# A change to a kernel

A Trainium2 kernel in raw Bass. Each change is traced through the code before it is run; then its result is given, and at the end why.

## The inputs

From the reference program:

~~~python
kernel_name = 'mk_gnn_ffn_d2_gnn_r8_6fffb8'
~~~

The reference program's inputs, by name, type and shape:

~~~text
x: float32 [6250, 256]
src: int32 [106250]
dst: int32 [106250]
edge_weight1: float32 [106250, 1]
L0_gnn_Wq: float32 [256, 256]
L0_gnn_Wk: float32 [256, 256]
L0_gnn_Wv: float32 [256, 256]
L0_gnn_Wp: float32 [256, 256]
L0_gnn_bp: float32 [256]
L0_gnn_ln1_g: float32 [256]
L0_gnn_ln1_b: float32 [256]
L0_gnn_ln2_g: float32 [256]
L0_gnn_ln2_b: float32 [256]
L0_gnn_W1: float32 [256, 1024]
L0_gnn_b1: float32 [1024]
L0_gnn_W2: float32 [1024, 256]
L0_gnn_b2: float32 [256]
L0_ffn_attention_mask: float32 [8, 1, 1, 512]
L0_ffn_wr: float32 [256, 1]
L0_ffn_br: float32 [1]
L0_ffn_w1: float32 [256, 1024]
L0_ffn_b1: float32 [1024]
L0_ffn_w2: float32 [1024, 256]
L0_ffn_b2: float32 [256]
L1_gnn_W: float32 [256, 256]
L1_gnn_a_src: float32 [8, 32]
L1_gnn_a_dst: float32 [8, 32]
L1_gnn_gamma: float32 [256]
L1_gnn_beta: float32 [256]
L1_ffn_router_w: float32 [8, 256]
L1_ffn_w1: float32 [8, 682, 256]
L1_ffn_w2: float32 [8, 256, 682]
L1_ffn_w3: float32 [8, 682, 256]
~~~

## The kernel

This version passes the check below. Parts that the changes do not touch are left out, as marked.

~~~python
from contextlib import ExitStack
import concourse.bass as bass
from concourse import mybir
F32 = mybir.dt.float32
I32 = mybir.dt.int32
BF16 = mybir.dt.bfloat16
ALU = mybir.AluOpType
ACT = mybir.ActivationFunctionType
AX = mybir.AxisListType
P = 128
N = 6250
D = 256
H = 8
# ... lines 14 to 17 left out
BLOCKS = 50
# ... lines 19 to 27 left out
DST_PAD = 1 << 20
NO_LANE = 200.0
BIG = 1.0e30
NEG = -1.0e38
U = 8
HALVES = -(-(EDGE_TILES + LAST_BLOCK) // U)
AGG = D + H
HC = HD + 1
CH = 16
QU = 4
SLOTS = 4
# ... lines 39 to 45 stand in the diff
KEEP = 3124
KEPT_BLOCKS = 2 * -(-KEEP // (2 * P))
EXPERTS = 8
EH = 682
MAX_TILES = (2 * N) // P + EXPERTS
EC = -(-EH // P)
EHALF = EH // 2
assert HALVES * U == CHUNKS_OF * CH
assert NPAD - N >= P and STEPS >= HALVES * U >= EDGE_TILES + LAST_BLOCK and HALVES % 2 == 0 and KEEP == int(0.5 * N) - 1
class Phase:
    def __init__(self, nc, name):
# ... lines 57 to 65 left out
    def sb(self, name, shape, dt=F32):
        return self.ctx.enter_context(self.nc.sbuf_tensor(f"{self.name}_{name}", shape, dt))
    def ps(self, name, shape, dt=F32):
        return self.ctx.enter_context(self.nc.psum_tensor(f"{self.name}_{name}", shape, dt))
    def sem(self, name):
        sem = self.ctx.enter_context(self.nc.semaphore(f"{self.name}_{name}"))
        self.sems.append(sem.num)
        return sem
# ... lines 74 to 77 left out
class Chain:
    def __init__(self, eng, sem):
        self.eng, self.sem, self.n = eng, sem, 0
    def after(self, ins):
        self.n += 1
        ins.then_inc(self.sem, 1)
        self.eng.wait_ge(self.sem, self.n)
        return ins
def step_tables(nc, g):
    with Phase(nc, "tab") as m:
# ... lines 88 to 118 left out
        ps_e = m.ps("ps_e", [P, 512])
        ps_r = [m.ps(f"ps_r{i}", [P, 512]) for i in range(2)]
        ps_t = [m.ps(f"ps_t{i}", [P, 512]) for i in range(3)]
        s_in, s_iota, s_set, s_cmp, s_pe, s_idx = (m.sem(x) for x in ("in", "iota", "set", "cmp", "pe", "idx"))
        s_v, s_cols, s_copied, s_side, s_part, s_rows, s_stored = (
# ... lines 124 to 152 left out
        def _(pool):
# ... lines 154 to 157 left out
            for w in range(WINDOWS):
                idx = bass.IndirectOffsetOnAxis(tile_idx[:, w:w + 1], 0)
# ... lines 160 to 194 left out
        def _(v):
            ch = Chain(v, s_v)
# ... lines 197 to 213 left out
            ch.after(nc.vector.tensor_tensor(blk[:], step_pw[:], tile_f[:], ALU.subtract))
            ch.after(nc.vector.tensor_scalar(blk[:], blk[:], float(LAST_BLOCK), float(-P), ALU.min, ALU.mult))
            v.wait_ge(s_pe, 2)
            nc.vector.tensor_copy(e_row[0:1, 0:512], ps_r[0][0:1, 0:512]).then_inc(s_v, 1)
            ch.n += 1
            ch.after(nc.vector.tensor_copy(e_row[0:1, 512:STEPS], ps_r[1][0:1, 0:STEPS - 512]))
            ch.after(nc.vector.tensor_tensor(b_row[:], step_row[0:1, :], e_row[:], ALU.subtract))
# ... lines 221 to 230 left out
            nc.vector.tensor_copy(g.step_same[:, 0:512], ps_r[0][:]).then_inc(s_v, 1)
            nc.vector.tensor_copy(g.step_same[:, 512:STEPS], ps_r[1][:, 0:STEPS - 512]).then_inc(s_v, 1)
# ... lines 233 to 235 left out
            nc.vector.tensor_copy(rows_b[:, 2], lane[:]).then_inc(s_v, 1)
# ... lines 237 to 254 left out
            for i in range(2):
                ch.after(nc.vector.tensor_reduce(keep[:, i], by_step[i], AX.X, ALU.min))
# ... lines 257 to 273 left out
def attend_edges(nc, g, qa):
    quarters, count = CH // QU, CHUNKS_OF
    groups = RING1 // QU
    with Phase(nc, "attend") as m:
        ring = m.sb("ring", [P, RING1, 2 * D])
# ... lines 279 to 281 left out
        sel_t, sel = m.sb("sel_t", [P, 2, QU, P]), m.sb("sel", [P, 2, QU, P])
        prod, dots = m.sb("prod", [P, QU, D]), m.sb("dots", [P, CH, H])
        score = m.sb("score", [P, H, CH])
        runs = m.sb("runs", [P, 2, P])
        fwd, most, less = m.sb("fwd", [P, P]), m.sb("most", [P, P]), m.sb("less", [P, P])
        prob_t, prob = m.sb("prob_t", [P, P]), m.sb("prob", [P, 2, H, CH])
        c_in, c_back, so_far = m.sb("c_in", [P, P]), m.sb("c_back", [P, P + 1]), m.sb("so_far", [1, H])
        carry = m.sb("carry", [P, 2])
        top, drop, grown = m.sb("top", [1, H]), m.sb("drop", [1, H]), m.sb("grown", [1, H])
        shrink = m.sb("shrink", [P, H])
        msg = m.sb("msg", [P, 2, QU, AGG])
        ps_gt = m.ps("ps_gt", [P, QU, P])
        ps_tp = m.ps("ps_tp", [P, 512])
        ps_q = [m.ps(f"ps_q{i}", [P, 2, D]) for i in range(QBANKS)]
        ps_c = m.ps("ps_c", [P, 32])
        ps_agg = [m.ps(f"ps_agg{i}", [P, 512]) for i in range(SUM_BANKS)]
# ... lines 298 to 302 left out
        s_off, s_rs, s_score, s_turned, s_runs, s_row, s_v, s_carry, s_less = (
            m.sem(k) for k in ("off", "rs", "score", "turned", "runs", "row", "v", "carry", "less"))
# ... lines 305 to 308 left out
        landed = m.sems_of_pool("row", groups)
# ... lines 310 to 313 left out
        V_OPS, LOADS, SET_OPS, PAIRS_DVE = 7, 11, 4, (CH - QU) // 2
        @block.sync
        def _(sp):
            sp.wait_ge(s_made, 2)
            def features(n):
                if n >= 2:
                    sp.wait_ge(s_gt, (n - 1) * quarters)
                sp.dma_start(feat[0:FEATS, n % 2], g.feat[:, n * CH:(n + 1) * CH, :].rearrange("f s e -> f (s e)")).then_inc(s_feat[n % 2], 16)
            def run_rows(n):
                r = n % 2
                if n >= 2:
                    sp.wait_ge(s_small, n - 1)
                    sp.wait_ge(s_less, n - 1)
# ... lines 327 to 366 left out
        def _(pe):
# ... lines 368 to 375 left out
            def query(c, pair, blocks):
                q, k = pair // 2, c * (CH // 2) + pair
                if pair % 2 == 0:
                    pe.wait_ge(s_rt, c * quarters + q + 1)
                if k >= QBANKS:
                    pe.wait_ge(s_prod, k - QBANKS + 1)
                for i in range(2):
                    u = pair * 2 + i
                    ins = nc.tensor.matmul(ps_q[k % QBANKS][:, i, :], sel_t[:, q % 2, u % QU, :],
                                           queries[:, bass.ds(blocks[u % U], 1), :].rearrange("p b d -> p (b d)"), start=True, stop=True)
                ins.then_inc(s_q, 1)
            def add_up(b, *steps):
                for u in steps:
                    q, i = u // QU, b * CH + u
                    if u % QU == 0:
                        pe.wait_ge(s_rs, b * quarters + q + 1)
                        pe.wait_ge(s_den, b * quarters + q + 1)
# ... lines 393 to 400 left out
            def turned_scores(a):
                pe.wait_ge(s_score, a + 1)
                if a >= 1:
                    pe.wait_ge(s_weights, a)
                nc.tensor.transpose(score_t, score[:].rearrange("p h u -> p (h u)"), g.ident[:]).then_inc(s_turned, 1)
            def row(a):
                pe.wait_ge(s_runs, a * 2 + 2)
                nc.tensor.matmul(by_head(tails)[:, :, 1:CH], runs[:, 0, P - 1:P], by_head(g.ident[:])[:, :, 0:CH - 1], start=True, stop=True)
                nc.tensor.matmul(tails_last, runs[:, 0, P - 1:P], g.ident[:, CH - 1:P:CH], start=True, stop=True)
                nc.tensor.transpose(heads, runs[:, 1, 0:1], g.ident[:]).then_inc(s_row, 1)
            def ends(a):
                pe.wait_ge(s_ends, a * 2 + 2)
                nc.tensor.matmul(carries[:, 0:8], c_in[:], g.ident[:, 0:8], start=True, stop=True)
                nc.tensor.matmul(carries[:, 8:16], c_back[:, 1:P + 1], g.ident[:, 0:8], start=True, stop=True).then_inc(s_carry, 1)
# ... lines 415 to 417 left out
            def at_node(a):
                pe.wait_ge(s_small, a + 1)
                pe.wait_ge(s_rs, a * quarters + 1)
# ... lines 421 to 423 left out
            pe.wait_ge(s_set, SET_OPS)
# ... lines 425 to 430 left out
            def turn(c, a, b, ahead):
# ... lines 432 to 447 left out
                if c is not None:
                    blocks = blocks_of(c, 1)
# ... lines 450 to 468 left out
                if c is not None:
                    query(c, 7, blocks)
# ... lines 471 to 495 left out
        def _(act):
            def one_hot_t(c, q):
                k = c * quarters + q
# ... lines 499 to 501 left out
                nc.scalar.activation(sel_t[:, q % 2], ps_gt[:], ACT.Relu, bias=1.0, scale=-1.0).then_inc(s_rt, 1)
            def one_hot(b, q):
                k = b * quarters + q
                if k >= 2:
                    act.wait_ge(s_agg, (k - 1) * QU)
                for u in range(QU):
                    step = k * QU + u
                    ins = nc.scalar.activation(sel[:, q % 2, u, :], g.lane[:], ACT.Square, bias=g.step_dst[:, step:step + 1], scale=-1.0)
                ins.then_inc(s_off, 1)
                act.wait_ge(s_off, k + 1)
                nc.scalar.activation(sel[:, q % 2], sel[:, q % 2], ACT.Relu, bias=1.0, scale=-1.0).then_inc(s_rs, 1)
            def denominators(b, q):
                k = b * quarters + q
# ... lines 515 to 518 left out
            def exps(a):
# ... lines 520 to 523 left out
                act.wait_ge(s_less, a + 1)
                nc.scalar.activation(prob_t[:], less[:], ACT.Exp).then_inc(s_prob_t, 1)
# ... lines 526 to 570 left out
        def _(v):
# ... lines 572 to 576 left out
            assert ch.n == SET_OPS
            nc.vector.memset(keep[:], NEG).then_inc(s_made, 1)
            v.wait_ge(s_made, 2)
            def done(a, op):
                v.wait_ge(s_v, a * V_OPS + op)
            def product(c, pair):
# ... lines 583 to 590 left out
                nc.vector.tensor_tensor(prod[:, at:at + 2, :], ps_q[k % QBANKS][:], ring[:, first:first + 2, 0:D], ALU.mult).then_inc(s_prod, 1)
            def dot(c, q):
                v.wait_ge(s_prod, c * (CH // 2) + q * 2 + 2)
                if q == 0 and c >= 1:
                    v.wait_ge(s_score, c)
                nc.vector.tensor_reduce(dots[:, q * QU:(q + 1) * QU, :].rearrange("p u h -> p (u h)"),
                                        prod[:].rearrange("p u (h d) -> p (u h) d", h=H), AX.X, ALU.add).then_inc(s_red, 1)
            def score_of(a):
                v.wait_ge(s_red, (a + 1) * quarters)
                if a >= 1:
                    v.wait_ge(s_turned, a)
                nc.vector.scalar_tensor_tensor(score[:].rearrange("p h u -> p u h"), dots[:], float(HD) ** -0.5,
                                               g.step_bias[:, a * CH:(a + 1) * CH].unsqueeze(2).to_broadcast([P, CH, H]),
                                               ALU.mult, ALU.add).then_inc(s_score, 1)
            def tails_of(a):
                v.wait_ge(s_turned, a + 1)
                v.wait_ge(s_rows[a % 2], (a // 2 + 1) * (16 * LOADS))
                nc.vector.tensor_tensor_scan(runs[:, 0], mask[:, a % 2, 0:P], score_t, NEG, ALU.add, ALU.max).then_inc(s_runs, 1)
            def heads_of(a):
                nc.vector.tensor_tensor_scan(runs[:, 1, ::-1], mask[:, a % 2, P:0:-1], score_t[:, ::-1], NEG,
                                             ALU.add, ALU.max).then_inc(s_runs, 1)
            def before(a):
                v.wait_ge(s_row, a + 1)
                if a >= 1:
                    done(a - 1, 3)
                nc.vector.tensor_copy(tails[:, 0:P:CH], so_far[:]).then_inc(s_v, 1)
# ... lines 617 to 622 left out
            def top_of(a):
                v.wait_ge(s_ends, a * 2 + 2)
                nc.vector.tensor_tensor(top[:], so_far[:], c_back[0:1, 0:P:CH], ALU.max).then_inc(s_v, 1)
            def drop_of(a):
                done(a, 2)
                nc.vector.tensor_tensor(drop[:], so_far[:], top[:], ALU.subtract).then_inc(s_drop, 1)
            def after(a):
                v.wait_ge(s_drop, a + 1)
                nc.vector.scalar_tensor_tensor(so_far[:], c_in[0:1, CH - 1:P:CH], keep_on[0:1, a % 2, CH - 1:CH], tails_last,
                                               ALU.add, ALU.max).then_inc(s_v, 1)
            def carry_of(a):
                v.wait_ge(s_carry, a + 1)
                nc.vector.tensor_copy(carry[:], carries[:, 0:16:8]).then_inc(s_v, 1)
            def forward(a):
                done(a, 4)
                nc.vector.tensor_tensor_scan(fwd[:], mask[:, a % 2, 0:P], score_t, carry[:, 0:1], ALU.add, ALU.max).then_inc(s_v, 1)
            def backward(a):
                done(a, 5)
                nc.vector.tensor_tensor_scan(most[:, ::-1], mask[:, a % 2, P:0:-1], fwd[:, ::-1], carry[:, 1:2],
                                             ALU.add, ALU.max).then_inc(s_v, 1)
            def minus_max(a):
# ... lines 644 to 646 left out
                nc.vector.tensor_tensor(less[:], score_t, most[:], ALU.subtract).then_inc(s_less, 1)
# ... lines 648 to 652 left out
            def rescale(b, at):
# ... lines 654 to 657 left out
                nc.vector.scalar_tensor_tensor(heads_at, shrinks.unsqueeze(2).to_broadcast([P, H, HC]), 1.0, heads_at,
                                               ALU.add, ALU.mult).then_inc(s_v, 1)
            def messages(b, pair):
# ... lines 661 to 663 left out
                if pair % 2 == 0 and b * quarters + q >= 2:
                    v.wait_ge(s_agg, (b * quarters + q - 1) * QU)
                nc.vector.tensor_tensor(msg[:, q % 2, u % QU:u % QU + 2].rearrange("p u (h c) -> p u h c", c=HC)[:, :, :, 0:HD],
                                        ring[:, first:first + 2, D:2 * D].rearrange("p u (h d) -> p u h d", h=H),
                                        prob[:, b % 2].rearrange("p h u -> p u h")[:, u:u + 2, :].unsqueeze(3)
                                        .to_broadcast([P, 2, H, HD]), ALU.mult).then_inc(s_msg, 1)
            def add(b, at, *steps):
                for u in steps:
                    i = b * CH + u
                    v.wait_ge(s_agg, i + 1)
                    if u == 0:
                        done(b, V_OPS)
                    else:
                        v.wait_ge(s_add, i)
                    nc.vector.scalar_tensor_tensor(at[u % U], at[u % U], g.step_same[:, i:i + 1], ps_agg[i % SUM_BANKS][:, 0:AGG],
                                                   ALU.mult, ALU.add).then_inc(s_add, 1)
            def rows_of(b, half):
                return [qa[:, 0:BLOCKS, :][:, bass.ds(x, 1), :].rearrange("p a d -> p (a d)")
                        for x in step_range(nc, g, mybir.EngineType.DVE, b * CH + half * U, U)]
            def of(x, op, *rest):
                if x is not None:
                    op(x, *rest)
            def turn(c, a, b):
                at = rows_of(b, 0) if b is not None else [None] * U
# ... lines 688 to 724 left out
                at = rows_of(b, 1) if b is not None else [None] * U
# ... lines 726 to 736 left out
            turn(0, None, None)
            turn(1, 0, None)
            for i in range(1, count - 1):
                turn(i + 1, i, i - 1)
            turn(None, count - 1, count - 2)
            turn(None, None, count - 1)
            v.wait_ge(s_add, count * CH)
def edges(nc, g, acc, dst_vals):
    slots, quarters, count = SLOTS, CH // QU, CHUNKS_OF
    with Phase(nc, g.next_name("edge")) as m:
        ring = m.sb("ring", [P, slots, CH, AGG])
# ... lines 748 to 758 stand in the diff
        prob_t, prob = m.sb("prob_t", [P, P]), m.sb("prob", [P, 2, H, CH])
        c_in, c_back, so_far = m.sb("c_in", [P, P]), m.sb("c_back", [P, P + 1]), m.sb("so_far", [1, H])
        carry = m.sb("carry", [P, 2])
        top, drop, grown = m.sb("top", [1, H]), m.sb("drop", [1, H]), m.sb("grown", [1, H])
        shrink = m.sb("shrink", [P, H])
# ... lines 764 to 778 stand in the diff
        s_in = [m.sem(f"in{i}") for i in range(slots)]
# ... lines 780 to 786 stand in the diff
            for n in range(count):
                r = n % slots
                if n >= slots:
                    sp.wait_ge(s_gt, (n - slots + 1) * quarters)
                    sp.wait_ge(s_small, n - slots + 1)
                sp.dma_start(feat[0:FEATS, r], g.feat[:, n * CH:(n + 1) * CH, :].rearrange("f s e -> f (s e)")).then_inc(s_in[r], 16)
                for h in range(H):
                    sp.dma_start(mask[h * CH:(h + 1) * CH, r], g.run_starts[n * CH:(n + 1) * CH, :]).then_inc(s_in[r], 16)
                for k in range(2):
                    sp.dma_start(keep[:, r, k, :, 1 - k:CH - k], g.keeps[k:k + 1, n * CH:(n + 1) * CH - 1].unsqueeze(1)
                                 .to_broadcast([1, H, CH - 1])).then_inc(s_in[r], 16)
                sp.dma_start(keep_on[:, r], g.keeps[0:1, n * CH:(n + 1) * CH]).then_inc(s_in[r], 16)
        @block.gpsimd
        def _(pool):
            for n in range(count):
                if n == 1:
                    pool.wait_ge(s_gt, 2)
                if n == 2:
                    pool.wait_ge(s_sd, quarters)
                if n == 3:
                    pool.wait_ge(s_turned, 1)
                for u in range(CH):
                    step = n * CH + u
                    if n >= slots:
                        pool.wait_ge(s_agg, step - slots * CH + 1)
                    nc.gpsimd.indirect_dma_start(ring[:, n % slots, u, :], None, g.head_rows,
                                                 bass.IndirectOffsetOnAxis(g.step_src[:, step:step + 1], 0)
                                                 ).then_inc(landed[n % slots], 16)
        @block.tensor
        def _(pe):
            def place_t(c, q):
                k = c * quarters + q
                if q == 0:
                    pe.wait_ge(s_in[c % slots], (c // slots + 1) * (16 * LOADS))
                if k >= 1:
                    pe.wait_ge(s_rt, k)
# ... lines 823 to 834 stand in the diff
                for u in steps:
                    q, i = u // QU, b * CH + u
                    if u % QU == 0:
                        pe.wait_ge(s_rs, b * quarters + q + 1)
                        pe.wait_ge(s_den, b * quarters + q + 1)
                    pe.wait_ge(s_msg, i + 1)
                    if i >= BANKS:
                        pe.wait_ge(s_add, i - BANKS + 1)
                    nc.tensor.matmul(ps_agg[i % BANKS][:, 0:AGG], sel[:, q % 2, u % QU, :], msg[:, q % 2, u % QU, :],
                                     start=True, stop=True).then_inc(s_agg, 1)
            def turned_scores(a):
                pe.wait_ge(s_score, a + 1)
                if a >= 1:
                    pe.wait_ge(s_weights, a)
                nc.tensor.transpose(score_t, score[:].rearrange("p h u -> p (h u)"), g.ident[:]).then_inc(s_turned, 1)
            def row(a):
                pe.wait_ge(s_runs, a * 2 + 2)
                nc.tensor.matmul(by_head(tails)[:, :, 1:CH], runs[:, 0, P - 1:P], by_head(g.ident[:])[:, :, 0:CH - 1], start=True, stop=True)
                nc.tensor.matmul(tails_last, runs[:, 0, P - 1:P], g.ident[:, CH - 1:P:CH], start=True, stop=True)
                nc.tensor.transpose(heads, runs[:, 1, 0:1], g.ident[:]).then_inc(s_row, 1)
            def ends(a):
                pe.wait_ge(s_ends, a * 2 + 2)
                nc.tensor.matmul(carries[:, 0:8], c_in[:], g.ident[:, 0:8], start=True, stop=True)
                nc.tensor.matmul(carries[:, 8:16], c_back[:, 1:P + 1], g.ident[:, 0:8], start=True, stop=True).then_inc(s_carry, 1)
# ... lines 859 to 861 left out
            def shrinks_of(a):
                pe.wait_ge(s_small, a + 1)
                pe.wait_ge(s_rs, a * quarters + 1)
                nc.tensor.matmul(shrinks, sel[:, 0, 0, :], shrink[:], start=True, stop=True).then_inc(s_shrink, 1)
            def blocks_of(c, half):
                return step_range(nc, g, mybir.EngineType.PE, c * CH + half * U, U)
            pe.wait_ge(s_set, SET_OPS)
            pe.wait_ge(s_made, 3)
            for half in range(2):
                blocks = blocks_of(0, half)
                for q in (2 * half, 2 * half + 1):
                    place_t(0, q)
                    at_node(0, q, blocks)
            place_t(1, 0)
            ahead = blocks_of(1, 0)
            def turn(c, a, b, ahead):
# ... lines 878 to 892 left out
                if a is not None:
                    row(a)
                if b is not None:
                    add_up(b, 6, 7)
                if c is not None:
                    blocks = blocks_of(c, 1)
# ... lines 899 to 902 left out
                if c is not None:
                    at_node(c, 2, blocks)
# ... lines 905 to 907 left out
                if c is not None:
                    at_node(c, 3, blocks)
# ... lines 910 to 928 left out
        def _(act):
            def one_hot_t(c, q):
                k = c * quarters + q
                act.wait_ge(s_gt, k + 1)
                if k >= 2:
                    act.wait_ge(s_sd, k - 1)
                nc.scalar.activation(sel_t[:, q % 2], ps_gt[:], ACT.Relu, bias=1.0, scale=-1.0).then_inc(s_rt, 1)
            def one_hot(b, q):
                k = b * quarters + q
                if k >= 2:
                    act.wait_ge(s_agg, (k - 1) * QU)
                for u in range(QU):
                    step = k * QU + u
                    ins = nc.scalar.activation(sel[:, q % 2, u, :], g.lane[:], ACT.Square, bias=g.step_dst[:, step:step + 1], scale=-1.0)
                ins.then_inc(s_off, 1)
                act.wait_ge(s_off, k + 1)
                nc.scalar.activation(sel[:, q % 2], sel[:, q % 2], ACT.Relu, bias=1.0, scale=-1.0).then_inc(s_rs, 1)
            def denominators(b, q):
                k = b * quarters + q
# ... lines 948 to 951 left out
            for s in range(slots):
                nc.scalar.activation(feat[:, s], g.edge_const[:].to_broadcast([P, CH * P]), ACT.Copy).then_inc(s_zero, 1)
            act.wait_ge(s_zero, slots)
            act.sem_inc(s_made, 1)
            for q in range(quarters):
                one_hot_t(0, q)
            one_hot_t(1, 0)
            def turn(c, a, b):
# ... lines 960 to 983 left out
                if a is not None:
                    act.wait_ge(s_less, a + 1)
                    nc.scalar.activation(prob_t[:], less[:], ACT.Exp).then_inc(s_prob_t, 1)
# ... lines 987 to 990 left out
                    nc.scalar.activation(prob[:, a % 2].rearrange("p h u -> p (h u)"), prob_e, ACT.Copy).then_inc(s_weights, 1)
                    one_hot(a, 1)
            turn(1, 0, None)
            for i in range(1, count - 1):
                turn(i + 1, i, i - 1)
            turn(None, count - 1, count - 2)
            turn(None, None, count - 1)
        @block.vector
        def _(v):
            ch = Chain(v, s_set)
            ch.after(nc.vector.memset(c_in[:], 0.0))
# ... lines 1002 to 1027 stand in the diff
            def tails_of(a):
                v.wait_ge(s_turned, a + 1)
                v.wait_ge(s_in[a % slots], (a // slots + 1) * (16 * LOADS))
                nc.vector.tensor_tensor_scan(runs[:, 0], mask[:, a % slots, 0:P], score_t, NEG, ALU.add, ALU.max).then_inc(s_runs, 1)
            def heads_of(a):
                nc.vector.tensor_tensor_scan(runs[:, 1, ::-1], mask[:, a % slots, P:0:-1], score_t[:, ::-1], NEG,
                                             ALU.add, ALU.max).then_inc(s_runs, 1)
            def before(a):
                v.wait_ge(s_row, a + 1)
                if a >= 1:
                    done(a - 1, 4)
                nc.vector.tensor_copy(tails[:, 0:P:CH], so_far[:]).then_inc(s_v, 1)
            def row_forward(a):
                done(a, 2)
                nc.vector.tensor_tensor_scan(c_in[0:1, :], flat(keep[0:1, a % slots, 0]), tails, NEG, ALU.add, ALU.max).then_inc(s_ends, 1)
            def row_backward(a):
                nc.vector.tensor_tensor_scan(c_back[0:1, P - 1::-1], flat(keep[0:1, a % slots, 1])[:, ::-1], heads[:, ::-1], NEG,
                                             ALU.add, ALU.max).then_inc(s_ends, 1)
            def top_of(a):
                v.wait_ge(s_ends, a * 2 + 2)
                nc.vector.tensor_tensor(top[:], so_far[:], c_back[0:1, 0:P:CH], ALU.max).then_inc(s_v, 1)
            def drop_of(a):
                done(a, 3)
                nc.vector.tensor_tensor(drop[:], so_far[:], top[:], ALU.subtract).then_inc(s_drop, 1)
            def after(a):
                v.wait_ge(s_drop, a + 1)
                nc.vector.scalar_tensor_tensor(so_far[:], c_in[0:1, CH - 1:P:CH], keep_on[0:1, a % slots, CH - 1:CH], tails_last,
                                               ALU.add, ALU.max).then_inc(s_v, 1)
            def carry_of(a):
                v.wait_ge(s_carry, a + 1)
                nc.vector.tensor_copy(carry[:], carries[:, 0:16:8]).then_inc(s_v, 1)
            def forward(a):
                done(a, 5)
                nc.vector.tensor_tensor_scan(fwd[:], mask[:, a % slots, 0:P], score_t, carry[:, 0:1], ALU.add, ALU.max).then_inc(s_v, 1)
            def backward(a):
                done(a, 6)
                nc.vector.tensor_tensor_scan(most[:, ::-1], mask[:, a % slots, P:0:-1], fwd[:, ::-1], carry[:, 1:2],
                                             ALU.add, ALU.max).then_inc(s_v, 1)
            def minus_max(a):
# ... lines 1067 to 1069 left out
                nc.vector.tensor_tensor(less[:], score_t, most[:], ALU.subtract).then_inc(s_less, 1)
# ... lines 1071 to 1075 left out
            def rescale(b, at):
# ... lines 1077 to 1080 left out
                nc.vector.scalar_tensor_tensor(by_head, shrinks.unsqueeze(2).to_broadcast([P, H, HC]), 1.0, by_head,
                                               ALU.add, ALU.mult).then_inc(s_v, 1)
            def message(b, *steps):
                for u in steps:
                    q = u // QU
                    v.wait_ge(s_weights, b + 1)
                    if b * quarters + q >= 2:
                        v.wait_ge(s_agg, (b * quarters + q - 1) * QU)
                    nc.vector.tensor_tensor(msg[:, q % 2, u % QU].rearrange("p (h c) -> p h c", c=HC)[:, :, 0:HD],
                                            ring[:, b % slots, u, 0:D].rearrange("p (h d) -> p h d", h=H),
                                            prob[:, b % 2, :, u].unsqueeze(2).to_broadcast([P, H, HD]), ALU.mult).then_inc(s_msg, 1)
            def add(b, at, *steps):
                for u in steps:
                    i = b * CH + u
                    v.wait_ge(s_agg, i + 1)
                    if u == 0:
                        done(b, 8)
                    else:
                        v.wait_ge(s_add, i)
                    nc.vector.tensor_tensor(at[u % U], at[u % U], ps_agg[i % BANKS][:, 0:AGG], ALU.add).then_inc(s_add, 1)
            def rows_of(b, half):
                return [acc[:, bass.ds(x, 1), :].rearrange("p a d -> p (a d)")
# ... lines 1103 to 1109 stand in the diff
                heads_of(a)
                before(a)
                row_forward(a)
                row_backward(a)
                top_of(a)
                drop_of(a)
                after(a)
                carry_of(a)
                forward(a)
                backward(a)
                minus_max(a)
                shrink_of(a)
# ... lines 1122 to 1128 stand in the diff
                add(b, at, 0)
                leaky(a)
                message(b, 6)
                add(b, at, 1)
                message(b, 7)
                add(b, at, 2)
                tails_of(a)
                add(b, at, 3)
                heads_of(a)
                message(b, 8)
                add(b, at, 4)
# ... lines 1140 to 1183 left out
class Count:
    def __init__(self, eng, sem, n, per):
        self.eng, self.sem, self.n, self.per, self.i = eng, sem, n, per, 0
    def step(self, ins):
        self.i += 1
        return ins.then_inc(self.sem, 1)
    def here(self):
        self.eng.wait_ge(self.sem, self.n * self.per + self.i)
    def then(self, ins):
        self.step(ins)
# ... lines 1194 to 1205 left out
def pair_rows(dram, n):
    return dram.rearrange("(b p) d -> p b d", p=P)[:, bass.ds(n * 2, 2), :]
# ... lines 1208 to 1218 left out
def norm_end(nc, c, stat, out, x, s_rstd, k, per):
    c.eng.wait_ge(s_rstd, c.n * per + k + 1)
    for b in range(2):
        ins = nc.vector.tensor_scalar(out[:, b, :], x[:, b, :], stat[:, 12 + 2 * b:13 + 2 * b], stat[:, 18 + b:19 + b],
                                      ALU.subtract, ALU.mult)
    c.then(ins)
# ... lines 1225 to 1227 left out
def spread(row, n):
    return row.rearrange("(a n) -> a n", a=1).to_broadcast([P, n])
def project_qkv(nc, g, qa):
    with Phase(nc, "qkv") as m:
# ... lines 1232 to 1237 left out
        ps_t = [m.ps(f"ps_t{i}", [P, 2, KC, P]) for i in range(2)]
        ps_kv = [[m.ps(f"ps_kv{i}{b}", [P, 2 * D]) for b in range(2)] for i in range(2)]
        ps_q = [m.ps(f"ps_q{i}", [P, 2, D]) for i in range(2)]
# ... lines 1241 to 1272 left out
        def _(v):
            nc.vector.memset(qa[:, :, D:AGG], 0.0).then_inc(s_blank, 1)
# ... lines 1275 to 1315 left out
        def _(act):
# ... lines 1317 to 1322 left out
            def turn(n, slot, more):
# ... lines 1324 to 1331 left out
                nc.scalar.activation(qa[:, 1:BLOCKS + 1, 0:D][:, bass.ds(n * 2, 2), :], ps_q[slot][:], ACT.Copy).then_inc(s_out, 1)
# ... lines 1333 to 1339 left out
def attention_out(nc, g, acc):
    with Phase(nc, "att") as m:
# ... lines 1342 to 1352 left out
        ps_t = [m.ps(f"ps_t{i}", [P, 2, KC, P]) for i in range(2)]
        ps_o = [m.ps(f"ps_o{i}", [P, 2, D]) for i in range(2)]
        s_rec = m.sem("rec")
        s_w, s_share, s_base, s_sum, s_var, s_rstd, s_scaled, s_out, s_t, s_ot, s_mm = (
            m.sem(k) for k in ("w", "share", "base", "sum", "var", "rstd", "scaled", "out", "t", "ot", "mm"))
# ... lines 1358 to 1383 left out
        def _(pool):
# ... lines 1385 to 1389 left out
            def biased_rows(n):
                pool.wait_ge(s_x[n % 2], (n // 2 + 1) * 16)
                if n >= 2:
                    pool.wait_ge(s_sum, (n - 2) * BEGIN + 1)
# ... lines 1394 to 1410 left out
        def _(pe):
# ... lines 1412 to 1420 left out
            def project(n):
                pe.wait_ge(s_ot, n + 1)
                if n >= 2:
                    pe.wait_ge(s_sum, (n - 2) * BEGIN + 1)
# ... lines 1425 to 1442 left out
        def _(v):
# ... lines 1444 to 1452 left out
            def end(n):
# ... lines 1454 to 1456 left out
                for b in range(2):
                    ins = nc.vector.scalar_tensor_tensor(u[:, at, b, :], t[:, at, b, :], stat[:, at, 12 + 2 * b:13 + 2 * b], vec[:, 1, :],
                                                         ALU.subtract, ALU.mult)
                ins.then_inc(s_scaled, 1)
# ... lines 1461 to 1464 left out
                for b in range(2):
                    ins = nc.vector.scalar_tensor_tensor(h1[:, at, b, :], u[:, at, b, :], stat[:, at, 18 + b:19 + b], vec[:, 2, :],
                                                         ALU.mult, ALU.add)
                ins.then_inc(s_out, 1)
# ... lines 1469 to 1473 left out
def ffn(nc, g, name, rows, w1, b1, w2, func, loads, vectors, outs, epilogue, per, norms=0, tokens=None):
# ... lines 1475 to 1477 left out
    with Phase(nc, name) as m:
# ... lines 1479 to 1532 left out
        def _(pool):
# ... lines 1534 to 1537 left out
            def gather(n, slot, more):
# ... lines 1539 to 1542 left out
                for b in range(2):
                    nc.gpsimd.indirect_dma_start(hx[:, slot, b, :], None, rows,
                                                 bass.IndirectOffsetOnAxis(idx[:, slot, b:b + 1], 0)).then_inc(s_x[slot], 16)
# ... lines 1546 to 1583 left out
        def _(act):
# ... lines 1585 to 1588 left out
            def index(n, slot):
                if late(n, 2):
                    act.wait_ge(s_x[slot], (n - slot) * x_step)
                nc.scalar.activation(idx[:, slot], tokens[:, bass.ds(n * 2, 2)], ACT.Copy).then_inc(s_idx, 1)
# ... lines 1593 to 1645 left out
def keep_top(nc, g):
    with Phase(nc, "top") as m:
# ... lines 1648 to 1665 left out
        before = m.sb("before", [P, P])
        run = m.sb("run", [P, BLOCKS + 1])
        zero = m.sb("zero", [P, BLOCKS])
        ps = m.ps("ps", [P, 512])
        ps_r = m.ps("ps_r", [P, 2, BLOCKS])
        s_in, s_v, s_pe, s_cnt, s_pool = (m.sem(x) for x in ("in", "v", "pe", "cnt", "pool"))
# ... lines 1672 to 1684 left out
        def _(pe):
            with pe.Fori(0, counts) as i:
                pe.wait_ge(s_cnt, i + 1)
                nc.tensor.matmul(ps[:, 0:TRIES], ones[:], cnt[:], start=True, stop=True).then_inc(s_pe, 1)
# ... lines 1689 to 1693 left out
        def _(v):
# ... lines 1695 to 1713 left out
            def total():
                nc.vector.tensor_reduce(cnt[:], hit[:], AX.X, ALU.add).then_inc(s_cnt, 1)
# ... lines 1716 to 1759 left out
def project_heads(nc, g, s_dst):
    ROWS, TURNED = 4, 3
    with Phase(nc, "hds") as m:
# ... lines 1763 to 1774 left out
        s_w, s_ln, s_sum, s_var, s_rstd, s_t, s_xt, s_mm, s_hh, s_fold, s_idx = (
            m.sem(k) for k in ("w", "ln", "sum", "var", "rstd", "t", "xt", "mm", "hh", "fold", "idx"))
# ... lines 1777 to 1810 left out
        def _(pool):
            def gather(n):
                if n >= ROWS:
                    pool.wait_ge(s_sum, (n - ROWS) * BEGIN + 1)
                for b in range(2):
                    nc.gpsimd.indirect_dma_start(r[:, n % ROWS, 1, b, :], None, g.kept_y,
                                                 bass.IndirectOffsetOnAxis(idx[:, n * 2 + b:n * 2 + b + 1], 0)).then_inc(s_y[n % ROWS], 16)
# ... lines 1818 to 1829 left out
        def _(v):
            def begin(n):
# ... lines 1832 to 1836 left out
                for b in range(2):
                    ins = nc.vector.scalar_tensor_tensor(x2[:, at, b, :], r[:, at, 1, b, :], g.factor[:, n * 2 + b:n * 2 + b + 1],
# ... lines 1839 to 1842 left out
            def end(n):
# ... lines 1844 to 1846 left out
                for b in range(2):
                    ins = nc.vector.tensor_scalar(xn[:, n % ROWS, b, :], x2[:, n % ROWS, b, :], stat[:, n % ROWS, 12 + 2 * b:13 + 2 * b],
                                                  stat[:, n % ROWS, 18 + b:19 + b], ALU.subtract, ALU.mult)
                ins.then_inc(s_ln, 1)
            def fold():
# ... lines 1852 to 1854 left out
                for i in range(2):
                    v.wait_ge(s_fold, i + 1)
                    nc.vector.tensor_reduce(w[:, :, D + i * H:D + (i + 1) * H], att[:, i].rearrange("p k (h d) -> p k h d", h=H),
                                            AX.X, ALU.add).then_inc(s_fold, 1)
# ... lines 1859 to 1893 left out
        def _(act):
# ... lines 1895 to 1899 left out
            def heads(n):
# ... lines 1901 to 1903 left out
                nc.scalar.activation(hh[:, n % 2], ps_o[n % 2][:, :, 0:AGG], ACT.Copy).then_inc(s_hh, 1)
                nc.scalar.activation(s_dst[:, n * 2:n * 2 + 2, :], ps_o[n % 2][:, :, AGG:AGG + H], ACT.Copy).then_inc(s_hh, 1)
# ... lines 1906 to 1912 left out
def graph2_out(nc, g, acc, logits, out):
    with Phase(nc, "out2") as m:
# ... lines 1915 to 1965 left out
        def _(pool):
            def share(n, slot):
                if late(n, 2):
                    pool.wait_ge(s_z, n - 1)
                nc.gpsimd.tensor_tensor(t[:, slot, 0].rearrange("p b (h d) -> p b h d", h=H), by_head[:, bass.ds(n * 2, 2), :, 0:HD],
                                        rec[:, bass.ds(n * 2, 2), :].unsqueeze(3).to_broadcast([P, 2, H, HD]), ALU.mult).then_inc(s_share, 1)
# ... lines 1972 to 1993 left out
        def _(act):
# ... lines 1995 to 2009 left out
            def router(n, slot):
# ... lines 2011 to 2015 left out
                nc.scalar.activation(logits[:, bass.ds(n * 2, 2), :], ps_l[slot][:], ACT.Copy).then_inc(s_log, 1)
# ... lines 2017 to 2044 left out
        def _(v):
# ... lines 2046 to 2058 left out
            def a_end(c, n, slot):
                for b in range(2):
                    ins = stt(u[:, b, :], t[:, slot, 1, b, :], stat[:, slot, 0, 12 + 2 * b:13 + 2 * b], vec[:, 0, :], ALU.subtract, ALU.mult)
# ... lines 2062 to 2066 left out
                for b in range(2):
                    ins = stt(z[:, slot, b, :], u[:, b, :], stat[:, slot, 0, 18 + b:19 + b], vec[:, 1, :], ALU.mult, ALU.add)
# ... lines 2069 to 2090 left out
def route(nc, g, logits):
    with Phase(nc, "route") as m:
        B, X = BLOCKS, EXPERTS
# ... lines 2094 to 2100 left out
        both = m.sb("both", [P, B, X])
        before = m.sb("before", [P, P])
# ... lines 2103 to 2117 left out
        s_i, s_v, s_pe, s_m = (m.sem(x) for x in ("i", "v", "pe", "m"))
# ... lines 2119 to 2204 left out
def invert(nc, g, pos, values, tiles, outs):
# ... lines 2206 to 2208 left out
    with Phase(nc, g.next_name("inv")) as m:
# ... lines 2210 to 2216 left out
        ps = m.ps("ps", [P, 512])
        s_i, s_v, s_ready, s_mm = (m.sem(k) for k in ("i", "v", "ready", "mm"))
# ... lines 2219 to 2232 left out
        def _(v):
# ... lines 2234 to 2239 left out
            for n in range(parts):
                k, b0 = n * part // BLOCKS, n * part % BLOCKS
                each = lambda a, width: a.unsqueeze(2).to_broadcast([P, part, width])
                row = lambda a, width: a.unsqueeze(1).to_broadcast([P, part, width])
# ... lines 2244 to 2257 left out
def experts(nc, g, out):
    with Phase(nc, "moe") as m:
# ... lines 2260 to 2283 left out
        rest = EH - (EC - 1) * P
# ... lines 2285 to 2469 left out
def program(nc, ins, out):
    g = Plan(ins)
    def dram(name, shape):
        return nc.dram_tensor(name, shape, F32).ap()
    g.norm, g.hidden, g.resid, g.x1n, g.x2, g.x3n = (
        dram(n, (NPAD, D)) for n in ("norm", "hidden", "resid", "x1n", "x2", "x3n"))
# ... lines 2476 to 2524 left out
def kernel(**inputs):
# ... lines 2526 to 2546 left out
    ins, fed = {}, {}
    for k, shape in INPUTS.items():
# ... lines 2549 to 2551 left out
        ins[k] = nc.dram_tensor(f"in_{k}", shape, mybir.dt.from_np(a.dtype), kind="ExternalInput").ap()
# ... lines 2553 to 2556 left out
~~~

## The check

Each version is built for the chip and then run in the instruction-level simulator with its race detector on. The run must end, and the outputs must be finite and agree with the reference within bounds. A version can fail by a data race, a semaphore race, a deadlock, NaN or inf, wrong values, a read of memory that it has not written, or a refusal by the build. The simulator fills memory that was never written with NaN and refuses most reads of bytes that still belong to an earlier tile.

## Change 1, to the kernel above

~~~diff
--- before.py
+++ after.py
@@ -39,7 +39,6 @@
 RING1 = 44
 BANKS = 3
 QBANKS, SUM_BANKS = 3, 2
-PARTS = 3
 CHUNKS_OF = HALVES * U // CH
 FEATS = 3
 LN_EPS = 1e-5
@@ -748,11 +747,8 @@
         feat = m.sb("feat", [P, slots, CH * P], BF16)
         mask = m.sb("mask", [P, slots, P + 1])
         keep, keep_on = m.sb("keep", [1, slots, 2, H, CH]), m.sb("keep_on", [1, slots, CH])
-        dst_parts = m.sb("dst_parts", [P, BLOCKS, H, PARTS], BF16)
-        rest = m.sb("rest", [P, BLOCKS, H])
-        sel_t = m.sb("sel_t", [P, 2, QU, P], BF16)
+        sel_t = m.sb("sel_t", [P, 2, QU, P])
         sel = m.sb("sel", [P, 2, QU, P])
-        dst_sum = m.sb("dst_sum", [P, CH, H])
         score = m.sb("score", [P, H, CH])
         runs = m.sb("runs", [P, 2, P])
         fwd, most, less = m.sb("fwd", [P, P]), m.sb("most", [P, P]), m.sb("less", [P, P])
@@ -764,15 +760,15 @@
         msg = m.sb("msg", [P, 2, QU, AGG])
         ps_gt = m.ps("ps_gt", [P, QU, P])
         ps_tp = m.ps("ps_tp", [P, 512])
-        ps_sd = m.ps("ps_sd", [P, CH, H, PARTS])
+        ps_sd = m.ps("ps_sd", [P, 2, CH, H])
         ps_c = m.ps("ps_c", [P, 32])
         ps_agg = [m.ps(f"ps_agg{i}", [P, 512]) for i in range(BANKS)]
         score_t, prob_e = ps_tp[:, 0:P], ps_tp[:, P:2 * P]
         tails, heads, tails_last = ps_tp[0:1, P:2 * P], ps_tp[0:1, 2 * P:3 * P], ps_tp[0:1, 3 * P:3 * P + H]
         carries, shrinks = ps_c[:, 0:16], ps_c[:, 16:16 + H]
         s_set, s_made, s_gt, s_rt, s_sd, s_off, s_rs = (m.sem(k) for k in ("set", "made", "gt", "rt", "sd", "off", "rs"))
-        s_sum, s_score, s_turned, s_runs, s_row, s_v, s_carry, s_less = (
-            m.sem(k) for k in ("sum", "score", "turned", "runs", "row", "v", "carry", "less"))
+        s_score, s_turned, s_runs, s_row, s_v, s_carry, s_less = (
+            m.sem(k) for k in ("score", "turned", "runs", "row", "v", "carry", "less"))
         s_ends, s_drop, s_grown, s_small, s_shrink, s_prob_t, s_prob = (
             m.sem(k) for k in ("ends", "drop", "grown", "small", "shrink", "prob_t", "prob"))
         s_weights, s_msg, s_den, s_agg, s_add, s_zero = (m.sem(k) for k in ("weights", "msg", "den", "agg", "add", "zero"))
@@ -780,7 +776,7 @@
         landed = m.sems_of_pool("row", slots)
         block = m.block()
         by_head = lambda t: t.rearrange("p (h u) -> p h u", h=H)
-        V_OPS, LOADS, SET_OPS = 8, 12, 10
+        V_OPS, LOADS, SET_OPS = 8, 12, 4
         @block.sync
         def _(sp):
             sp.wait_ge(s_made, 3)
@@ -823,12 +819,12 @@
                 nc.tensor.matmul(ps_gt[:].rearrange("p u e -> p (u e)"), g.lane_feat[:],
                                  feat[:, c % slots, q * QU * P:(q + 1) * QU * P], start=True, stop=True).then_inc(s_gt, 1)
             def at_node(c, q, blocks):
-                if q == 0 and c >= 1:
-                    pe.wait_ge(s_sum, c)
+                if q == 0 and c >= 2:
+                    pe.wait_ge(s_v, (c - 2) * V_OPS + 1)
                 pe.wait_ge(s_rt, c * quarters + q + 1)
                 for u in range(QU):
-                    ins = nc.tensor.matmul(ps_sd[:, q * QU + u].rearrange("p h a -> p (h a)"), sel_t[:, q % 2, u, :],
-                                           dst_parts[:, bass.ds(blocks[(q * QU + u) % U], 1)].rearrange("p b h a -> p (b h a)"),
+                    ins = nc.tensor.matmul(ps_sd[:, c % 2, q * QU + u], sel_t[:, q % 2, u, :],
+                                           dst_vals[:, bass.ds(blocks[(q * QU + u) % U], 1), :].rearrange("p b h -> p (b h)"),
                                            start=True, stop=True)
                 ins.then_inc(s_sd, 1)
             def add_up(b, *steps):
@@ -1002,26 +998,18 @@
             ch.after(nc.vector.memset(c_back[:], 0.0))
             ch.after(nc.vector.memset(shrink[:], 0.0))
             ch.after(nc.vector.memset(so_far[:], NEG))
-            ch.after(nc.vector.tensor_copy(rest[:], dst_vals[:]))
-            for p in range(PARTS):
-                ch.after(nc.vector.tensor_copy(dst_parts[:, :, :, p], rest[:]))
-                if p < PARTS - 1:
-                    ch.after(nc.vector.tensor_tensor(rest[:], rest[:], dst_parts[:, :, :, p], ALU.subtract))
             assert ch.n == SET_OPS
             nc.vector.memset(keep[:], NEG).then_inc(s_made, 1)
             nc.vector.memset(acc[:], 0.0).then_inc(s_made, 1)
             flat = lambda t: t.rearrange("p h u -> p (h u)")
             def done(a, op):
                 v.wait_ge(s_v, a * V_OPS + op)
-            def dst_part(a):
-                v.wait_ge(s_sd, (a + 1) * quarters)
-                nc.vector.tensor_reduce(dst_sum[:].rearrange("p u h -> p (u h)"), ps_sd[:].rearrange("p u h a -> p (u h) a"), AX.X, ALU.add).then_inc(s_sum, 1)
             def both_parts(a):
                 v.wait_ge(landed[a % slots], (a // slots + 1) * (16 * CH))
-                v.wait_ge(s_sum, a + 1)
+                v.wait_ge(s_sd, (a + 1) * quarters)
                 if a >= 1:
                     v.wait_ge(s_turned, a)
-                nc.vector.tensor_tensor(score[:].rearrange("p h u -> p u h"), dst_sum[:], ring[:, a % slots, :, D:AGG], ALU.add).then_inc(s_v, 1)
+                nc.vector.tensor_tensor(score[:].rearrange("p h u -> p u h"), ps_sd[:, a % 2], ring[:, a % slots, :, D:AGG], ALU.add).then_inc(s_v, 1)
             def leaky(a):
                 done(a, 1)
                 nc.vector.scalar_tensor_tensor(flat(score[:]), flat(score[:]), 0.2, flat(score[:]), ALU.mult, ALU.max).then_inc(s_score, 1)
@@ -1103,7 +1091,6 @@
                         for x in step_range(nc, g, mybir.EngineType.DVE, b * CH + half * U, U)]
             v.wait_ge(s_made, 3)
             def first(a):
-                dst_part(a)
                 both_parts(a)
                 leaky(a)
                 tails_of(a)
@@ -1122,7 +1109,6 @@
             def turn(a, b):
                 at = rows_of(b, 0)
                 message(b, 0, 1, 2, 3)
-                dst_part(a)
                 message(b, 4, 5)
                 rescale(b, at[0])
                 both_parts(a)
~~~

### Trace

1. The hunks in order:
   - `PARTS` goes.
   - In `edges`, `dst_parts`, `rest` and `dst_sum` go, and `sel_t` turns from BF16 to F32.
   - `ps_sd` changes from `[P, CH, H, PARTS]` to `[P, 2, CH, H]`, and `s_sum` goes.
   - `SET_OPS` drops from 10 to 4.
   - `at_node` waits on `s_v` instead of `s_sum`, writes half `c % 2` of `ps_sd` and reads `dst_vals` directly.
   - The set-up copies and subtracts go.
   - `dst_part` goes with both its calls. `both_parts` waits on `s_sd` and reads `ps_sd[:, a % 2]`.

2. Removed names. `PARTS` was used in `dst_parts`, `ps_sd` and the set-up loop, and all three change. `dst_sum` was written in `dst_part` and read in `both_parts`, and both uses go. `s_sum` was waited on in `at_node` and `both_parts`, and both are rewritten. The other `s_sum` names, such as `(n - 2) * BEGIN + 1`, belong to other phases. In the semaphore tuple, seven names meet seven strings, in the same order.

3. Space. SBUF loses 50·8·3·2 = 2400 bytes, 1600 bytes and 16·8·4 = 512 bytes per partition. `sel_t` grows from 2·4·128·2 = 2048 to 4096 bytes. The net is 2464 bytes fewer. `ps_sd` goes from 1536 to 1024 bytes, inside one 2 KiB bank, and the other PSUM tensors keep their sizes.

4. The set-up count. The chain on `s_set` now holds the memsets of `c_in`, `c_back`, `shrink` and `so_far`, so `ch.n` is 4 and `assert ch.n == SET_OPS` holds. The PE wait `pe.wait_ge(s_set, SET_OPS)` asks for 4 and gets 4. The `s_made` increments are untouched: two memsets and ACT's `act.sem_inc(s_made, 1)` make the 3 that PE and DVE want.

5. Matmul operands. The stationary operand is `sel_t[:, q % 2, u, :]`, F32 [128,128]. The moving operand is one block of `dst_vals`, [128, 8]. Is `dst_vals` of matching type and shape? The removed `tensor_copy(rest[:], dst_vals[:])` shows [P, 50, 8], so the "p b h -> p (b h)" view gives 8 columns. The output `ps_sd[:, c % 2, q * QU + u]` is also [P, 8]. Its allocation line is left out. The other fp32 pair in the same style, `sel_t` with `queries` in `attend_edges`, uses the same form. ACT writes `sel_t` by `activation(..., ACT.Relu, bias=1.0, scale=-1.0)` and only the output type alters.

6. Who writes `dst_vals` before PE reads it? The value comes in as an argument, and the old code read it on DVE in its first set-up ops with no in-phase wait on its producer. It is therefore complete when the phase begins. PE additionally waits for `s_made` at 3, which DVE raises after its set-up. Nothing printed in `edges` writes `dst_vals`, so a late read by PE meets no writer.

7. Values. The old path split an fp32 value into three bf16 terms, multiplied each by a one-hot and summed. The new path multiplies the fp32 value by the one-hot. Each output has one nonzero term at most, or none for padding, so the sum is the same to fp32 precision. Every matmul carries `start=True`, which clears bits over the bank but not data. No group accumulates over several matmuls, so a cleared bit in the neighbouring half costs nothing.

8. `sel_t` reuse. `one_hot_t(c, q)` waits for `s_sd >= k - 1` when k >= 2. `at_node` still increments `s_sd` once per quarter, after its last matmul. For k = 2 it asks for 1, which is quarter 0 finished. The slot is free.

9. The wait value on `s_v`. The first `s_v` op of chunk a is `both_parts(a)`, and `rescale(b)` is op 8. In DVE `turn(a, b)`, `rescale(a - 1)` comes before `both_parts(a)`, so `both_parts(a)` brings the count to 8a + 1. For c = 2 the wait asks for 1, and `both_parts(0)` has read half 0. For c = 3 it asks for 9, and half 1 has been read. The last chunk follows the same formula. Only DVE raises `s_v`, so no foreign increment can meet it. Byte reuse of each half is closed.

10. Data into `both_parts`. It waits for `s_sd >= (a + 1) * quarters`: 4 for a = 0, 8 for a = 1. That covers all four quarters of the chunk. Could an early quarter of the next chunk fill the count? PE issues quarters in order, and the Trainium skill's "TensorE: Matmul & The Clock Gate" says that matmuls complete in program order, so the count stays exact. The inputs are one PSUM tensor and one SBUF tensor, within the one-PSUM-input rule. `score` is still guarded by `s_turned`.

11. Deadlock. `at_node(c, 0)` needs `both_parts(c - 2)`, which needs quarters of c - 2 and rows gathered for c - 2. The old wait needed chunk c - 1 to be reduced, which is later. The new wait is weaker, so it adds no cycle. DVE loses the two `dst_part` calls, whose `s_sd` wait moves later. At count's end no wait names a chunk beyond the last.

12. Bank sharing. Both halves of `ps_sd` lie in one bank, and "PSUM — Partial Sum Buffer" in the Trainium skill says that a TensorE write and a VectorE read of one bank and quadrant collide even at disjoint columns. Can `at_node(c, q)` run while DVE reads half `(c - 1) % 2`? For q = 2 and q = 3 it cannot: in PE's `turn`, `row(a)` comes first and waits for `s_runs >= a * 2 + 2`. The scans raising that follow `both_parts(a)`, with a = c - 1, through `s_score` and `s_turned`.

13. For q = 0 and q = 1 the calls stand in the left-out lines ahead of `row(a)`, as does `turned_scores(a)`, whose `pe.wait_ge(s_score, a + 1)` also follows `both_parts(a)`. If `turned_scores(a)` comes first, the bank is ordered. If `at_node(c, 0)` comes first, the new wait covers only chunk c - 2 and the bank is open to both engines. The preloaded `ahead` blocks leave this second order plausible. The printed lines do not decide it.

14. Weighing. Counts, shapes, values and byte reuse all close. The riskiest new access is PE's write of one half of `ps_sd` beside DVE's read of the other. Step 9's `s_v` wait closes it by bytes, and `row(a)` closes it by bank for the later quarters. The first two quarters remain the one exposure, as a possible bank conflict. The forecast leans to a pass.

Verdict before the run: it passes the check (chance of passing: 64 in 100).

### Result

The version failed with a data race.

~~~text
PsumBankConflict: PSUM bank conflict (core 0): PE WRITE(edge1_ps_sd) and the earlier DVE READ(edge1_ps_sd) both use PSUM bank 2, partitions 0-31, and nothing orders them: the earlier instruction is DVE instruction #4160 and engine PE is only synchronized with DVE instructions through #4159.
Prior Instruction I-62339 : DVE TensorTensor wait:S[edge1_sd]>=4 out=[dt.float32@edge1_score_set:[[128, 128], [1, 16], [16, 8]]] in=[dt.float32@edge1_ps_sd_set:[[256, 128], [1, 128]], dt.float32@edge1_ring_set+256:[[16896, 128], [264, 16], [1, 8]]] op=AluOpType.add  update:S[edge1_v]++1
Current Instruction I-46677 :  PE Matmult out=[dt.float32@edge1_ps_sd_set+128:[[256, 128], [1, 8]]] in=[dt.float32@graph2_s_dst_set:R[PE_tmp_46675][[400, 128], [1, 8]], dt.float32@edge1_sel_t_set:[[1024, 128], [1, 128]]] start_tensor_calc=True stop_tensor_calc=True tile_size=(128, 128) tile_position=(0, 0) 
~~~

## Trying a fix

Step 13 found this: PE's write at `ps_sd` offset 128 is chunk 1, step 0, which has no `s_v` wait. DVE #4160, waiting `edge1_sd` >= 4, is `both_parts(0)` reading half 0, and both use bank 2. A repair has to put the halves in separate banks, which keeps the change's double buffering.

~~~diff
--- before.py
+++ after.py
@@ -761,5 +761,5 @@
         ps_gt = m.ps("ps_gt", [P, QU, P])
         ps_tp = m.ps("ps_tp", [P, 512])
-        ps_sd = m.ps("ps_sd", [P, 2, CH, H])
+        ps_sd = [m.ps(f"ps_sd{i}", [P, 4 * CH, H]) for i in range(2)]
         ps_c = m.ps("ps_c", [P, 32])
         ps_agg = [m.ps(f"ps_agg{i}", [P, 512]) for i in range(BANKS)]
@@ -824,5 +824,5 @@
                 pe.wait_ge(s_rt, c * quarters + q + 1)
                 for u in range(QU):
-                    ins = nc.tensor.matmul(ps_sd[:, c % 2, q * QU + u], sel_t[:, q % 2, u, :],
+                    ins = nc.tensor.matmul(ps_sd[c % 2][:, q * QU + u], sel_t[:, q % 2, u, :],
                                            dst_vals[:, bass.ds(blocks[(q * QU + u) % U], 1), :].rearrange("p b h -> p (b h)"),
                                            start=True, stop=True)
@@ -1010,5 +1010,5 @@
                 if a >= 1:
                     v.wait_ge(s_turned, a)
-                nc.vector.tensor_tensor(score[:].rearrange("p h u -> p u h"), ps_sd[:, a % 2], ring[:, a % slots, :, D:AGG], ALU.add).then_inc(s_v, 1)
+                nc.vector.tensor_tensor(score[:].rearrange("p h u -> p u h"), ps_sd[a % 2][:, 0:CH], ring[:, a % slots, :, D:AGG], ALU.add).then_inc(s_v, 1)
             def leaky(a):
                 done(a, 1)
~~~

Each half now fills its own 2 KiB bank, so PE writing chunk c never shares a bank with DVE reading c - 1, and the `s_v` wait orders c against c - 2. The banks are `ps_gt` 1, `ps_tp` 1, `ps_sd` 2, `ps_c` 1 and `ps_agg` 3, eight in all, as many as `attend_edges` uses. The remaining risk is an ordering that the removed `s_sum` wait supplied elsewhere, in lines left out; it weighs little. Chance of passing: 87 in 100.

The patched version passed the check.

The run confirms that separate banks for the two parities remove the conflict; it was not run on a chip. The patch cures the fault with no added wait: PE may still write chunk c while DVE reads chunk c - 1. It gives up PSUM space, since each tensor takes 2048 bytes per partition and `both_parts` reads the first 512. The pass does not show whether that padding was needed. Separate banks are also not the only repair, as "has to" suggests: a wait in `at_node(c, 0)` for `both_parts(c - 1)` would order the pair too, and would give up that overlap.

## Why change 1 failed

The deciding rule is that TensorE and VectorE may not use one PSUM bank and quadrant at once, even at disjoint columns. It comes from the Trainium skill's page "PSUM — Partial Sum Buffer".

In the passing kernel `pe.wait_ge(s_sum, c)` made PE wait for `dst_part(c - 1)`, the read of `ps_sd`.

A chip would be harmed if the two overlapped: the page measured a collision error and mostly wrong data in colliding reads.

The trace in hindsight. Steps 12 and 13 found the right bank and pair of engines, but step 14 discounted them: "The forecast leans to a pass." Step 13 left open whether `turned_scores(a)` comes before `at_node(c, 0)`, and the verdict leaned on that chance. Those calls are not printed; the message settles their order for chunk 1, since a wait for `s_score` at 1 before the write would have put PE behind `both_parts(0)`.

The purpose of the change pointed the other way. If `turned_scores(a)` came first, its `s_score` wait would already cover `both_parts(c - 1)`, and the second half and the new wait on chunk c - 2 would gain nothing. The diff removes the wait on chunk c - 1 in order to let PE run ahead, within one bank.

Step 9 tried c = 2, c = 3 and the last chunk, but not c = 1, which the guard `c >= 2` exempts and which failed. Step 14's "closes it by bytes" answers a question that a bank rule does not ask. The patched version keeps that wait, which covers the reader of the same bank once each parity has its own.

In step 5, "Its allocation line is left out" follows the sentence on `ps_sd`, whose allocation is printed; the one missing is that of `dst_vals`.

To carry over. When a PSUM buffer that TensorE writes and VectorE or ScalarE reads is split into halves and the producer's wait is relaxed from chunk c - 1 to c - 2, check that the halves lie in different 2 KiB banks, or that another wait still orders the write after the read of chunk c - 1. Include the first trip that the new guard exempts.
